# A change to a kernel

A Trainium2 kernel in raw Bass. Each change is traced through the code before it is run; then its result is given, and at the end why.

## The inputs

From the reference program:

~~~python
kernel_name = 'mk_metaformer_d1_conv_nchw256_r4_e692e5'
~~~

The reference program's inputs, by name, type and shape:

~~~text
x: float32 [16, 64, 32, 32]
L0_conv_w1: float32 [64, 64, 2, 3]
L0_conv_gamma1: float32 [64]
L0_conv_beta1: float32 [64]
L0_conv_mean1: float32 [64]
L0_conv_var1: float32 [64]
L0_conv_w2: float32 [64, 64, 2, 3]
L0_conv_gamma2: float32 [64]
L0_conv_beta2: float32 [64]
L0_conv_mean2: float32 [64]
L0_conv_var2: float32 [64]
L0_ffn_gate_w: float32 [64, 16]
L0_ffn_gate_b: float32 [16]
L0_ffn_w1: float32 [16, 64, 128]
L0_ffn_w2: float32 [16, 64, 128]
L0_ffn_w3: float32 [16, 128, 64]
~~~

## The kernel

This version passes the check below. Parts that the changes do not touch are left out, as marked.

~~~python
from contextlib import ExitStack
import concourse.bass as bass
from concourse import mybir
ALU = mybir.AluOpType
ACT = mybir.ActivationFunctionType
AX = mybir.AxisListType
F32 = mybir.dt.float32
F32R = mybir.dt.float32r
BF16 = mybir.dt.bfloat16
F16 = mybir.dt.float16
U32 = mybir.dt.uint32
I32 = mybir.dt.int32
P = 128
EPS_CONV_LN = 1e-6
EPS_TOKEN_LN = 1e-5
EPS_BN = 1e-5
MASKED = -3.0e38
LEAST_WEIGHT = 2.0 ** -30
EXPONENT_BITS = 0x7F800000
LINES = 20
PER_LINE = 4
def times(a, b):
    if a == 0 or b == 0:
        return 0
    return (0, 1, 2, 3)[1 + (a - 1 + b - 1) % 3]
def expert_on(line, place):
    if line >= 16:
        return 4 * (line - 16) + place
    return 4 * place + (times(line // 4, place) ^ (line % 4))
AT_WEIGHT, AT_TOKEN, ROW = 64, 68, 72
NOWHERE = 1 << 20
ROUNDER = 1.5 * 2.0 ** 30
def metaformer_kernel(nc, x, w1, gamma1, beta1, mean1, var1, w2, gamma2, beta2, mean2, var2,
                      gate_w, gate_b, ffn_w1, ffn_w2, ffn_w3, out):
    B, C, H, W = x.shape
    E, D, HID = ffn_w1.shape
    _, _, KH, KW = w1.shape
    HW = H * W
    PAIRS = B // 2
    CW = 512
    CH = HW // CW
    ROWS = CW // W
    TPC = CW // P
    TILES = 2 * CH * TPC
    TOKENS = B * HW
    PAGES = TOKENS // P + LINES - 1
    BY = 4
    GROUPS = -(-PAGES // BY)
    STRIDE = 2 * D
    PAYLOADS = 4
    LOADS = 8
    OUTS = 4
    LAG = 4
    SCALED = 2
    SOON = 24
    KNOWN = PAIRS - 2
    TAPS = [(i, j) for i in range(KH) for j in range(KW)]
# ... lines 58 to 60 left out
    pages = nc.dram_tensor("pages", [GROUPS * BY * P, ROW], F32, kind="Internal").ap()
    results = nc.dram_tensor("results", [TOKENS, D], F32, kind="Internal").ap()
    with ExitStack() as ctx:
        def sb(name, shape, dt):
            return ctx.enter_context(nc.sbuf_tensor(name, shape, dt))
        def bank(name, cols=CW):
            return ctx.enter_context(nc.psum_tensor(name, [P, cols], F32))
        def sem(name):
            return ctx.enter_context(nc.semaphore(name))
        ident = sb("ident", [P, P], F32)
# ... lines 71 to 111 left out
        largest = sb("largest", [P, 3], F32)
        largest_of = sb("largest_of", [3, 1], F32)
        largest_on = sb("largest_on", [3, 3], F32)
        three_ones = sb("three_ones", [3, P], F32)
        scales = sb("scales", [P, 2], F32)
        unscale = sb("unscale", [P, 2], F32)
# ... lines 118 to 208 left out
        small = bank("small")
# ... lines 210 to 213 left out
        gate_ps = small[:, 32:32 + TILES * E]
        largest_ps = small[:, 32 + TILES * E:CW]
        chosen_ps = lines[:, (TILES + 1) * LINES:(TILES + 1) * LINES + P].bitcast(BF16)
        count_ps = lines[:, 0:TILES * LINES].rearrange("p (t l) -> p t l", l=LINES)
# ... lines 218 to 224 left out
        taps_signed, taps_turned, bn_turned = sem("taps_signed"), sem("taps_turned"), sem("bn_turned")
        weights_made, hi_made, lo_made, reduced = sem("weights_made"), sem("hi_made"), sem("lo_made"), sem("reduced")
        spread_ready, roster_made, experts_set = sem("spread_ready"), sem("roster_made"), sem("experts_set")
        order_link, order_turned, order_made = sem("order_link"), sem("order_turned"), sem("order_made")
        centered, signed, squared, copied = sem("centered"), sem("signed"), sem("squared"), sem("copied")
# ... lines 230 to 238 left out
        var2_ready, var2_read, rstd2_ready = sem("var2_ready"), sem("var2_read"), sem("rstd2_ready")
# ... lines 240 to 256 left out
        PM_IDENT, PM_MEAN, PM_GATE, PM_TABLES, PM_BN = 3, 8, 11, 18, 19
        DM_CENTER, DM_ZEROS, DM_TWICE, DM_EPS, DM_ALL = 5, 8, 10, 12, 15
        WM_LARGEST, WM_SCALES = 4, 10
        block = ctx.enter_context(nc.Block())
        def cols(c):
            return slice(c * CW, (c + 1) * CW)
        def pages_of(g):
            return min(BY, PAGES - BY * g)
        def groups_of_pair(q):
            ahead = LINES if q < KNOWN - 1 else 0
            return min(GROUPS, -(-(TILES * (q + 1) + LINES - 1 + ahead) // BY))
        EARLY = PAIRS - 3
# ... lines 269 to 272 left out
            def load(q):
                if q >= 2:
                    sp.wait_ge(x2_ready, CH * (q - 1))
                sp.dma_start(x_in[q % 2][:, :], x_pairs[q]).then_inc(x_loaded[q % 2], 16)
# ... lines 277 to 293 left out
            def result_rows(q):
                return results[q * TILES * P:(q + 1) * TILES * P, :].rearrange("(p t) d -> p t d", t=TILES)
            def result_load(q):
                if q >= 4:
                    sp.wait_ge(back_ready, CH * (q - 3))
                sp.dma_start(result_in[q % 4], result_rows(q)).then_inc(result_loaded[q], 16)
            def result_store(q):
                sp.wait_ge(back_read, CH * (q + 1))
                sp.dma_start(out_pairs[q], out_sb[q % OUTS]).then_inc(stored[q % OUTS], 16)
# ... lines 303 to 326 left out
            def all_returned(groups):
                for i in range(LOADS):
                    sp.wait_ge(returned[i], 16 * sum(pages_of(g) for g in range(i, groups, LOADS)))
# ... lines 330 to 348 left out
        def _(pool):
            pool.memset(ident[:, :], 0.0).then_inc(pool_made, 1)
            pool.memset(mean_mat[:, :], 0.0).then_inc(pool_made, 1)
            pool.wait_ge(pool_made, 2)
            pool.affine_select(out=ident[:, :], in_=ident[:, :], compare_op=ALU.not_equal, fill=1.0,
                               base=0, pattern=[[-1, P]], channel_multiplier=1).then_inc(pool_made, 1)
            for half in range(2):
# ... lines 356 to 385 left out
            def scatter(q):
                pool.wait_ge(channels_ready, CH * (q + 1))
                pool.wait_ge(slots_ready, q + 1)
                for t in range(TILES):
                    pool.indirect_dma_start(
                        out=pages, out_offset=bass.IndirectOffsetOnAxis(ap=slot_int[q % PAYLOADS][:, t:t + 1], axis=0),
                        in_=payload[q % PAYLOADS][:, t, :], in_offset=None)\
                        .then_inc(scattered[q % PAYLOADS], 16)
# ... lines 394 to 407 left out
        def _(act):
# ... lines 409 to 420 left out
            def sign(c, q):
                act.wait_ge(centered, CH * q + c + 1)
                if q and c == 0:
                    act.wait_ge(conv1_ready, CH * q)
                act.activation(sign1[:, c * ROWS:(c + 1) * ROWS, 1:W + 1],
                               cen[c].rearrange("p (h w) -> p h w", w=W), ACT.Sign).then_inc(signed, 1)
            def square(c, q):
                if q == 1 and c == 0:
                    act.wait_ge(var_ready, 1)
                if q >= 2 and c == 0:
                    act.wait_ge(var2_ready, q - 1)
                act.activation(sq[:, cols(c)], cen[c], ACT.Square).then_inc(squared, 1)
            def copy(c, q):
                if q and c == 0:
                    act.wait_ge(x_ln_ready, CH * q)
                act.activation(xc[:, cols(c)], cen[c], ACT.Copy).then_inc(copied, 1)
            def root(n, q):
                if n == 1:
                    act.preload_act_table_set("natural_log_exp_and_others")
                act.wait_ge((var_ready, var2_ready)[n], q + 1)
                if q:
                    act.wait_ge((rstd_ready, rstd2_ready)[n], q)
                act.activation(log_var[:, n, :], var_ps[n], ACT.Ln, bias=both_eps[:, n:n + 1]).then_inc(log_made[n], 1)
                act.wait_ge(log_made[n], q + 1)
                act.activation(guess[:, n, :], log_var[:, n, :], ACT.Exp, scale=-0.5).then_inc(guessed[n], 1)
            def wide(c, q):
                act.wait_ge(rstd_ready, q + 1)
                if q:
                    act.wait_ge(norm_ready, CH * (q - 1) + c + 1)
                half = TILES // 2
                act.activation(rstd_wide[:, c * half:(c + 1) * half, :],
                               rstd[:, 0, c * half:(c + 1) * half].unsqueeze(2).to_broadcast([P, half, C]), ACT.Copy)\
                    .then_inc(widened, 1)
            def conv1(c, q):
                act.wait_ge(conv1_ready, CH * q + c + 1)
                act.activation(branch1[:, cols(c)], cv[c], ACT.Relu, scale=bn[:, 0, 0:1], bias=bn[:, 0, 1:2])\
                    .then_inc(relu1_ready, 1)
                act.wait_ge(relu1_ready, CH * q + c + 1)
                if q and c == 0:
                    act.wait_ge(conv2_ready, CH * q)
                act.activation(sign2[:, c * ROWS:(c + 1) * ROWS, 1:W + 1],
                               branch1[:, cols(c)].rearrange("p (h w) -> p h w", w=W), ACT.Sign)\
                    .then_inc(conv1_read, 1)
            def relu(c, q):
                act.wait_ge(conv2_read, CH * q + c + 1)
                act.activation(bn_sum[:, cols(c)], bn_sum[:, cols(c)], ACT.Relu, bias=bn[:, 1, 1:2])\
                    .then_inc(relu_ready, 1)
            def square2(c, q):
                act.wait_ge(centered2, CH * q + c + 1)
                if c == 0:
                    act.wait_ge(var_ready, min(q + 2, PAIRS))
                    if q == PAIRS - 1:
                        act.wait_ge(var2_ready, q)
                act.activation(sq[:, cols(c)], cen[c], ACT.Square).then_inc(squared2, 1)
            def copy2(c, q):
                if q and c == 0:
                    act.wait_ge(gate_ready, q)
                act.activation(xc2[:, cols(c)], cen[c], ACT.Copy).then_inc(copied2, 1)
            def gap_tangent(q):
                act.wait_ge(gap_ready, q + 1)
                if q:
                    act.wait_ge(weights_placed, q)
                act.activation(gap_tanh[:, :], gap[:, :], ACT.Tanh, scale=0.5).then_inc(gap_done, 1)
            def chosen_copy(q):
                act.wait_ge(chosen_turned, q + 1)
                if q:
                    act.wait_ge(counts_ready, q)
                act.activation(chosen_t[:, :, :].rearrange("p a n -> p (a n)"), chosen_ps, ACT.Square)\
                    .then_inc(chosen_read, 1)
            def make_hi(m):
                if m == 0:
                    act.wait_ge(blanked, 64)
                    act.wait_ge(up_in[0], 32)
                else:
                    act.wait_ge(weights_made, WM_SCALES)
                if m == 0:
                    act.activation(up_w[:, :, 0, :], up_raw[:, 0, :, :], ACT.Copy).then_inc(hi_made, 1)
                elif m == 1:
                    act.activation(up_w[:, :, 1, :], up_raw[:, 1, :, :], ACT.Copy, scale=scales[:, 0:1])\
                        .then_inc(hi_made, 1)
                else:
                    act.activation(down_w[:, :, 0:D], down_raw[:, :, :], ACT.Copy, scale=scales[:, 1:2])\
                        .then_inc(hi_made, 1)
            act.wait_ge(dve_made, DM_ZEROS)
            for t in range(PAIRS + 3):
                a, s, b, r = t, t - 1, t - 2, t - 3
                if 0 <= b < PAIRS:
                    for c in range(CH):
                        square2(c, b)
                    for c in range(CH):
                        copy2(c, b)
                if t == 1:
                    act.wait_ge(dve_made, DM_ALL)
                if 0 <= s < PAIRS:
                    for c in range(CH):
                        conv1(c, s)
                if 0 <= b < PAIRS:
                    root(1, b)
                if a < PAIRS:
                    for c in range(CH):
                        sign(c, a)
                    for c in range(CH):
                        square(c, a)
                    for c in range(CH):
                        copy(c, a)
                if t == 3:
                    make_hi(2)
                if r >= 0:
                    chosen_copy(r)
                if 0 <= s < PAIRS:
                    for c in range(CH):
                        relu(c, s)
                if a < PAIRS:
                    root(0, a)
                    for c in range(CH):
                        wide(c, a)
                if r >= 0:
                    gap_tangent(r)
                if t == 1:
                    make_hi(0)
                if t == 3:
                    make_hi(1)
            def rows_high(g):
                act.wait_ge(rows_turned, g + 1)
                if g >= 2:
                    act.wait_ge(up_ready, BY * (g - 1))
                width = pages_of(g) * P
                act.activation(xs_hi[g % 2][:, 0:width], small[:, 0:width], ACT.Copy).then_inc(xs_hi_ready, 1)
            def silu(n):
                act.wait_ge(up_ready, n + 1)
                if n >= 2:
                    act.wait_ge(hidden_done, n - 1)
                gates = up[n % 2][:, :].rearrange("p (j m h) -> p j m h", j=PER_LINE, m=2)[:, :, 0, :]
                act.activation(act_s[n % 2].rearrange("p (j h) -> p j h", j=PER_LINE), gates, ACT.Silu)\
                    .then_inc(silu_done, 1)
                g, k = n // BY, n % BY
                for j in range(SCALED):
                    last = act.activation(scaled[n % 2][:, j * HID:(j + 1) * HID],
                                          up[n % 2][:, (2 * j + 1) * HID:(2 * j + 2) * HID], ACT.Copy,
                                          scale=page_in[g % LOADS][:, k, D + AT_WEIGHT + j:D + AT_WEIGHT + j + 1])
                last.then_inc(scaled_done, 1)
            def hidden_high(n):
                act.wait_ge(hidden_turned, n + 1)
                if n >= 3:
                    act.wait_ge(down_done, n - 2)
                act.activation(hidden_hi[n % 3][:, :], turn[n % 2][:, :], ACT.Copy).then_inc(hi_done, 1)
            def low_copy(g):
                n = pages_of(g)
                act.wait_ge(down_done, BY * g + n)
                if g >= 2:
                    act.wait_ge(result_ready, g - 1)
                both = lines[:, :].rearrange("p (n a d) -> p n a d", n=BY, a=2)
                act.activation(low_sum[g % 2][:, 0:n, :], both[:, 0:n, 1, :], ACT.Copy).then_inc(low_read, 1)
            rows_high(0)
            for n in range(PAGES + LAG + 1):
# ... lines 576 to 579 left out
                if n < PAGES:
                    silu(n)
                if n % BY == 2 and n // BY + 1 < GROUPS:
                    rows_high(n // BY + 1)
            for q in range(EARLY, PAIRS):
# ... lines 585 to 588 left out
        def _(pe):
            def transpose_taps():
                pe.wait_ge(taps_signed, 2)
                turned_taps = turn[0][:, :].bitcast(BF16)
                for t in range(len(TAPS)):
                    last = pe.transpose(turned_taps[:, t * P:(t + 1) * P],
                                        conv_sign[:, t, :, :].rearrange("p a c -> p (a c)"), ident_b[:, :])
                last.then_inc(taps_turned, 1)
            def transpose_batch_norms():
                pe.wait_ge(dve_made, DM_TWICE)
                pe.transpose(turn[1][:, 0:8], bn_twice[:, :, :].rearrange("v a c -> v (a c)"), ident[0:8, 0:8])\
                    .then_inc(bn_turned, 1)
            def center(c, q):
                if c == 0:
                    pe.wait_ge(x_loaded[q % 2], 16 * (q // 2 + 1))
                if q == 1:
                    pe.wait_ge(copied, c + 1)
                if q >= 2:
                    pe.wait_ge(copied2, CH * (q - 2) + c + 1)
                for half in range(2):
                    at = slice(c * CW + half * CW // 2, c * CW + (half + 1) * CW // 2)
                    last = pe.matmul(cen[c][:, half * CW // 2:(half + 1) * CW // 2], center_mat[:, :],
                                     x_in[q % 2][:, at], start=True, stop=True)
                last.then_inc(centered, 1)
            def center2(c, q):
                pe.wait_ge(copied, CH * min(q + 1, PAIRS - 1) + c + 1)
                if q == PAIRS - 1:
                    pe.wait_ge(copied2, CH * (q - 1) + c + 1)
                pe.wait_ge(x2_ready, CH * q + c + 1)
                for half in range(2):
                    at = slice(c * CW + half * CW // 2, c * CW + (half + 1) * CW // 2)
                    last = pe.matmul(cen[c][:, half * CW // 2:(half + 1) * CW // 2], center_mat[:, :],
                                     x2[:, q, at], start=True, stop=True)
                last.then_inc(centered2, 1)
            def conv(which, c, q):
                if which == 0:
                    if c == 0:
                        pe.wait_ge(signed, CH * (q + 1) + 1)
                    if q:
                        pe.wait_ge(conv2_read, CH * (q - 1) + c + 1)
                else:
                    pe.wait_ge(conv1_read, CH * (q + 1))
                image = (sign1, sign2)[which]
                for t, (i, j) in enumerate(TAPS):
                    last = pe.matmul(cv[c], conv_w[:, which, t, :],
                                     image[:, c * ROWS + i:(c + 1) * ROWS + i, j:j + W],
                                     start=(t == 0), stop=(t == len(TAPS) - 1))
                last.then_inc((conv1_ready, conv2_ready)[which], 1)
            def variance(n, q):
                pe.wait_ge((squared, squared2)[n], CH * (q + 1))
                if n == 0 and q >= 2:
                    pe.wait_ge(gate_read, q - 1)
                if n == 0 and q == 1:
                    pe.wait_ge(var_read, 1)
                if n == 1:
                    pe.wait_ge(var_read, min(q + 2, PAIRS))
                    if q == PAIRS - 1:
                        pe.wait_ge(gate_read, q)
                for j in range(TILES // 2):
                    last = pe.matmul(var_ps[n][:, 2 * j:2 * j + 2], sq[:, j * P:(j + 1) * P], mean_col[:, :],
                                     start=True, stop=True)
                last.then_inc((var_ready, var2_ready)[n], 1)
            def norm(c, q):
                pe.wait_ge(widened, CH * q + c + 1)
                if q == 1:
                    pe.wait_ge(x_ln_ready, c + 1)
                if q >= 2:
                    pe.wait_ge(channels_ready, CH * (q - 2) + c + 1)
                for t in range(TPC):
                    j = c * TPC + t
                    last = pe.transpose(turn[c][:, t * P:(t + 1) * P],
                                        rstd_wide[:, 2 * j:2 * j + 2, :].rearrange("p a c -> p (a c)"), ident[:, :])
                last.then_inc(norm_ready, 1)
            def turn_channels(c, q):
                pe.wait_ge(copied2, CH * q + c + 1)
                pe.wait_ge(x_ln_ready, CH * min(q + 1, PAIRS - 1) + c + 1)
                if q == PAIRS - 1:
                    pe.wait_ge(channels_ready, CH * (q - 1) + c + 1)
                for t in range(TPC):
                    j = c * TPC + t
                    last = pe.transpose(turn[c][:, t * P:(t + 1) * P], xc2[:, j * P:(j + 1) * P], ident[:, :])
                last.then_inc(turned_ready, 1)
            def gate(q):
                pe.wait_ge(var2_read, q + 1)
                for j in range(TILES // 2):
                    last = pe.matmul(gate_ps[:, j * 2 * E:(j + 1) * 2 * E], xc2[:, j * P:(j + 1) * P],
                                     gate_mat[:, :, :].rearrange("p a e -> p (a e)"), start=True, stop=True)
                last.then_inc(gate_ready, 1)
            def turn_chosen(q):
                pe.wait_ge(chosen_ready, q + 1)
                if q:
                    pe.wait_ge(slots_ready, q)
                for half in range(2):
                    last = pe.transpose(chosen_ps[:, half * P:(half + 1) * P],
                                        chosen[:, half * 8:(half + 1) * 8, :].rearrange("p t e -> p (t e)"),
                                        ident_b[:, :])
                last.then_inc(chosen_turned, 1)
            def count(q):
                pe.wait_ge(chosen_read, q + 1)
                for half in range(2):
                    last = pe.matmul(lines[:, half * 8 * LINES:(half + 1) * 8 * LINES], chosen_t[:, half, :],
                                     incident[:, :, :].rearrange("p t l -> p (t l)"), start=True, stop=True)
                last.then_inc(counts_ready, 1)
            def rank(q):
                pe.wait_ge(hot_ready, q + 1)
                pe.matmul(rank_ps, upper_b[:, :], line_hot[:, :, :], start=True, stop=False, skip_group_check=True)
                pe.matmul(rank_ps, ident_b[:, :], left_b[:, :].unsqueeze(1).to_broadcast([P, TILES + 1, LINES]),
                          start=False, stop=False, skip_group_check=True)
                for s in range(1, TILES + 1):
                    last = pe.matmul(rank_ps[:, s:TILES + 1, :], ones_b[:, :], line_hot[:, 0:TILES + 1 - s, :],
                                     start=False, stop=(s == TILES), skip_group_check=True)
                last.then_inc(ranks_ready, 1)
            pe.wait_ge(dve_made, DM_CENTER)
            for t in range(PAIRS + 3):
                a, s, b, r = t, t - 1, t - 2, t - 3
                if 0 <= s < PAIRS:
                    if s == 0:
                        pe.wait_ge(weights_made, 1)
                    for c in range(CH):
                        conv(0, c, s)
                        if t == 3 and c == 0:
                            pe.wait_ge(spread_ready, 2)
                            pe.matmul(largest_ps[:, P:P + 3], three_ones[:, :], largest_on[:, :], start=True, stop=True)\
                                .then_inc(reduced, 1)
                if 0 <= b < PAIRS:
                    if t == 3:
                        pe.wait_ge(weights_made, WM_LARGEST + 1)
                    variance(1, b)
                    for c in range(CH):
                        turn_channels(c, b)
                if a < PAIRS:
                    for c in range(CH):
                        center(c, a)
                    if a == 0:
                        transpose_taps()
                        transpose_batch_norms()
                if 0 <= s < PAIRS:
                    for c in range(CH):
                        conv(1, c, s)
                if 0 <= b < PAIRS:
                    if b == 0:
                        pe.wait_ge(gate_in, 48)
                    gate(b)
                if r >= 0:
                    turn_chosen(r)
                if a < PAIRS:
                    if a == 0:
                        pe.wait_ge(pool_made, PM_GATE)
                        pe.wait_ge(dve_made, DM_TWICE + 1)
                        pe.wait_ge(weights_made, 1)
                    variance(0, a)
                if r >= 0:
                    if r == 0:
                        pe.wait_ge(tables_made, 12)
                    count(r)
                if 0 <= s < PAIRS:
                    for c in range(CH):
                        center2(c, s)
                if a < PAIRS:
                    for c in range(CH):
                        norm(c, a)
                if r >= 0:
                    rank(r)
                if t == PAIRS + 1:
                    pe.wait_ge(order_link, 18)
                    pe.transpose(largest_ps[0:2, 0:P], page_at[:, :], ident[:, :]).then_inc(order_turned, 1)
                if t == 2:
                    pe.wait_ge(weights_made, WM_LARGEST)
                    pe.transpose(largest_ps[0:3, 0:P], largest[:, :], ident[:, :]).then_inc(reduced, 1)
            def turn_rows(g):
                pe.wait_ge(page_loaded[g % LOADS], 32 * (BY * (g // LOADS) + pages_of(g)))
                if g:
                    pe.wait_ge(xs_ready, g)
                for k in range(pages_of(g)):
                    last = pe.transpose(small[:, k * P:(k + 1) * P], page_in[g % LOADS][:, k, 0:2 * D], ident[:, :])
                last.then_inc(rows_turned, 1)
            def experts_of(n):
                _, values = nc.values_load_multi_w_load_instructions(
                    roster[n % P:n % P + 1, n // P, :],
                    engines=[mybir.EngineType.PE], min_val=0, max_val=(E - 1) * STRIDE,
                    skip_runtime_bounds_check_because="the offsets are sums of one of a line's experts and zeros")
                return values
            def up_product(n, experts):
                g, k = n // BY, n % BY
                if k == 0:
                    pe.wait_ge(xs_ready, g + 1)
                if n >= 2:
                    pe.wait_ge(hidden_done, n - 1)
                weights = up_w[:, :, :, :].rearrange("p e m h -> p (e m h)")
                for j, e in enumerate(experts):
                    target = up[n % 2][:, 2 * j * HID:2 * (j + 1) * HID]
                    pe.matmul(target, xs_hi[g % 2][:, k * P:(k + 1) * P], weights[:, bass.ds(e * 2, 2 * HID)],
                              start=True, stop=False)
                    last = pe.matmul(target, xs_lo[g % 2][:, k * P:(k + 1) * P], weights[:, bass.ds(e * 2, 2 * HID)],
                                     start=False, stop=True)
                last.then_inc(up_ready, 1)
            def turn_hidden(n):
                if n + 2 >= PAGES:
                    pe.wait_ge(hidden_done, n + 1)
                if n >= 2:
                    pe.wait_ge(lo_done, n - 1)
                if n + 1 in back_step:
                    q, c = back_step[n + 1]
                    pe.wait_ge(back_read, CH * q + c + 1)
                for j in range(PER_LINE):
                    last = pe.transpose(turn[n % 2][:, j * P:(j + 1) * P], hidden[n % 3][:, j * P:(j + 1) * P],
                                        ident[:, :])
                last.then_inc(hidden_turned, 1)
            def down_product(n, experts):
                if n + 2 >= PAGES:
                    pe.wait_ge(lo_done, n + 1)
                g, k = n // BY, n % BY
                if k == 0 and g:
                    pe.wait_ge(result_ready, g)
                weights = down_w[:, :, :].rearrange("p e w -> p (e w)")
                at = k * 2 * D
                for j, e in enumerate(experts):
                    pe.matmul(lines[:, at:at + 2 * D], hidden_hi[n % 3][:, j * P:(j + 1) * P],
                              weights[:, bass.ds(e, 2 * D)], start=(j == 0), stop=False, skip_group_check=True)
                    last = pe.matmul(lines[:, at:at + D], hidden_lo[n % 3][:, j * P:(j + 1) * P],
                                     weights[:, bass.ds(e, D)], start=False, stop=(j == PER_LINE - 1),
                                     skip_group_check=True)
                last.then_inc(down_done, 1)
            def turn_back(c, q, target):
                pe.wait_ge(result_loaded[q] if q < PAIRS - 1 else last_loaded[c], 16)
                for t in range(TPC):
                    j = c * TPC + t
                    last = pe.transpose(target[:, t * P:(t + 1) * P],
                                        result_in[q % 4][:, 2 * j:2 * j + 2, :].rearrange("p a d -> p (a d)"),
                                        ident[:, :])
                last.then_inc(back_ready, 1)
            turn_rows(0)
# ... lines 821 to 823 left out
            for n in range(PAGES + LAG):
                if n < PAGES:
                    up_product(n, experts[n])
                if n % BY == 1 and n // BY + 1 < GROUPS:
                    turn_rows(n // BY + 1)
                if 0 <= n - 2 < PAGES:
# ... lines 830 to 844 left out
        def _(dve):
# ... lines 846 to 849 left out
            dve.wait_ge(pool_made, PM_MEAN - 1)
            dve.tensor_copy(ident_b[:, :], ident[:, :]).then_inc(dve_made, 1)
            dve.tensor_tensor(center_mat[:, :], ident[:, :], mean_mat[:, :], ALU.subtract).then_inc(dve_made, 1)
            for n, eps in enumerate((EPS_CONV_LN, EPS_TOKEN_LN)):
                dve.memset(both_eps[:, n:n + 1], eps).then_inc(dve_made, 1)
# ... lines 855 to 878 left out
            def place_taps():
                dve.wait_ge(taps_turned, 1)
                dve.wait_ge(dve_made, DM_ZEROS)
                turned_taps = turn[0][:, :].bitcast(BF16)[:, 0:len(TAPS) * P]
                turned_taps = turned_taps.rearrange("p (t k o) -> p t k o", t=len(TAPS), k=2)
                for half in range(2):
                    rows = slice(half * C, (half + 1) * C)
                    for k in range(2):
                        last = dve.tensor_copy(conv_w[rows, k, :, rows], turned_taps[rows, :, k, :])
                last.then_inc(weights_made, 1)
            def make_tables():
                dve.wait_ge(pool_made, PM_TABLES)
# ... lines 891 to 904 left out
                dve.memset(all_one[:, :], 1.0)
                dve.memset(three_ones[:, :], 1.0)
                for i in range(PAYLOADS):
                    dve.memset(payload[i][:, :, AT_TOKEN + 1:ROW], 0.0)
# ... lines 909 to 948 left out
            def find_largest(m):
                if m < 2:
                    dve.wait_ge(up_in[m], 32)
                    source = up_raw[:, m, :, :].rearrange("p e h -> p (e h)")
                else:
                    dve.wait_ge(down_in, 16)
                    source = down_raw[:, :, :].rearrange("p e d -> p (e d)")
                dve.tensor_reduce(largest[:, m:m + 1], source, AX.X, ALU.max, apply_absolute_value=True)\
                    .then_inc(weights_made, 1)
            def spread_largest():
                dve.wait_ge(reduced, 1)
                dve.tensor_reduce(largest_of[:, :], largest_ps[0:3, 0:P], AX.X, ALU.max).then_inc(spread_ready, 1)
                dve.wait_ge(spread_ready, 1)
                dve.tensor_scalar(largest_on[:, :], ident[0:3, 0:3], largest_of[:, 0:1], None, ALU.mult)\
                    .then_inc(spread_ready, 1)
            def scale_weights():
                def then(ins, count):
                    ins.then_inc(weights_made, 1)
                    dve.wait_ge(weights_made, count)
                dve.wait_ge(reduced, 2)
                then(dve.tensor_scalar(largest[:, :], largest_ps[:, P:P + 3], LEAST_WEIGHT, None, ALU.max), 5)
                then(dve.tensor_tensor(largest[:, 1:2], largest[:, 0:1], largest[:, 1:2], ALU.mult), 6)
                then(dve.reciprocal(scales[:, :], largest[:, 1:3]), 7)
                then(dve.tensor_scalar(scales[:, 0:1], scales[:, 0:1], 2.0 ** 14 / D ** 2, None, ALU.mult), 8)
                then(dve.tensor_scalar(scales[:, 1:2], scales[:, 1:2], 2.0 ** 14, None, ALU.mult), 9)
                then(dve.tensor_scalar(scales[:, :].bitcast(U32), scales[:, :].bitcast(U32), EXPONENT_BITS, None,
                                       ALU.bitwise_and), 10)
                then(dve.scalar_tensor_tensor(out=unscale[:, 0:1], in0=scales[:, 0:1], scalar=2.0, in1=scales[:, 1:2],
                                              op0=ALU.mult, op1=ALU.mult), 11)
                dve.reciprocal(unscale[:, 1:2], unscale[:, 0:1]).then_inc(weights_made, 1)
            def make_low(m):
                dve.wait_ge(hi_made, (1, 3, 2)[m])
                if m == 0:
                    dve.tensor_tensor(up_w[D:P, :, 0, :], up_raw[D:P, 0, :, :], up_w[D:P, :, 0, :].bitcast(F32),
                                      ALU.subtract).then_inc(lo_made, 1)
                elif m == 1:
                    dve.scalar_tensor_tensor(out=up_w[D:P, :, 1, :], in0=up_raw[D:P, 1, :, :], scalar=scales[D:P, 0:1],
                                             in1=up_w[D:P, :, 1, :].bitcast(F32), op0=ALU.mult, op1=ALU.subtract)\
                        .then_inc(lo_made, 1)
                else:
                    dve.scalar_tensor_tensor(out=down_w[:, :, D:2 * D], in0=down_raw[:, :, :], scalar=scales[:, 1:2],
                                             in1=down_w[:, :, 0:D], op0=ALU.mult, op1=ALU.subtract).then_inc(lo_made, 1)
            links = 0
            def then(ins):
                nonlocal links
                links += 1
                ins.then_inc(route_link, 1)
            def settled(back=0):
                dve.wait_ge(route_link, links - back)
            def spread(a, n):
                return a.unsqueeze(2).to_broadcast([P, TILES, n])
            def x_norm(c, q):
                dve.wait_ge(norm_ready, CH * q + c + 1)
                dve.wait_ge(copied, CH * q + c + 1)
                dve.tensor_tensor(x_ln[:, cols(c)], turn[c][:, :], xc[:, cols(c)], ALU.mult).then_inc(x_ln_ready, 1)
            def conv2(c, q):
                dve.wait_ge(conv2_ready, CH * q + c + 1)
                dve.wait_ge(x_ln_ready, CH * q + c + 1)
                dve.scalar_tensor_tensor(out=bn_sum[:, cols(c)], in0=cv[c], scalar=bn[:, 1, 0:1],
                                         in1=x_ln[:, cols(c)], op0=ALU.mult, op1=ALU.add).then_inc(conv2_read, 1)
            def residual(c, q):
                dve.wait_ge(relu_ready, CH * q + c + 1)
                dve.tensor_tensor(x2[:, q, cols(c)], x_in[q % 2][:, cols(c)], bn_sum[:, cols(c)], ALU.add)\
                    .then_inc(x2_ready, 1)
            def newton(n, q):
                dve.wait_ge(guessed[n], q + 1)
                if n == 0 and q:
                    dve.wait_ge(widened, CH * q)
                eps = (EPS_CONV_LN, EPS_TOKEN_LN)[n]
                dve.scalar_tensor_tensor(out=slack[:, n, :], in0=guess[:, n, :], scalar=-0.5, in1=guess[:, n, :],
                                         op0=ALU.mult, op1=ALU.mult).then_inc(refined[n], 1)
                dve.wait_ge(refined[n], q + 1)
                dve.scalar_tensor_tensor(out=slack[:, n, :], in0=var_ps[n], scalar=eps, in1=slack[:, n, :],
                                         op0=ALU.add, op1=ALU.mult).then_inc((var_read, var2_read)[n], 1)
                dve.wait_ge((var_read, var2_read)[n], q + 1)
                dve.scalar_tensor_tensor(out=rstd[:, n, :], in0=slack[:, n, :], scalar=1.5, in1=guess[:, n, :],
                                         op0=ALU.add, op1=ALU.mult).then_inc((rstd_ready, rstd2_ready)[n], 1)
            def channels(c, q):
                dve.wait_ge(turned_ready, CH * q + c + 1)
                dve.wait_ge(rstd2_ready, q + 1)
                if c == 0 and q >= PAYLOADS:
                    dve.wait_ge(scattered[q % PAYLOADS], 16 * TILES * (q // PAYLOADS))
                half = slice(c * TILES // 2, (c + 1) * TILES // 2)
                dve.tensor_tensor(payload[q % PAYLOADS][:, half, 0:C],
                                  turn[c][:, :].rearrange("p (t d) -> p t d", d=C),
                                  rstd[:, 1, half].unsqueeze(2).to_broadcast([P, TILES // 2, C]), ALU.mult)\
                    .then_inc(channels_ready, 1)
            def ranks():
                return first_rank[:, :].unsqueeze(1).to_broadcast([P, TILES, E])
# ... lines 1038 to 1051 left out
            def score(q):
                dve.wait_ge(gate_ready, q + 1)
                dve.wait_ge(rstd2_ready, q + 1)
                dve.tensor_tensor(logits[:, :, :], gate_ps.rearrange("p (t e) -> p t e", e=E),
                                  spread(rstd[:, 1, :], E), ALU.mult).then_inc(gate_read, 1)
                dve.wait_ge(gate_read, q + 1)
                then(dve.tensor_tensor(logits[:, :, :], logits[:, :, :],
                                       gate_bias[:, :].unsqueeze(1).to_broadcast([P, TILES, E]), ALU.add))
            def first_choice():
                settled()
                top_one(0, pick1)
                then(dve.scalar_tensor_tensor(out=logits[:, :, :], in0=pick1[:, :, :], scalar=MASKED,
                                              in1=logits[:, :, :], op0=ALU.mult, op1=ALU.add))
            def second_choice(q):
                settled()
                if q:
                    dve.wait_ge(chosen_turned, q)
                top_one(1, pick2)
                dve.tensor_tensor(chosen[:, :, :], pick1[:, :, :], pick2[:, :, :], ALU.subtract).then_inc(chosen_ready, 1)
            def places(q):
                dve.wait_ge(chosen_ready, q + 1)
                signed_points = chosen[:, :, :].rearrange("p t (x y) -> p t x y", y=4)
                then(dve.tensor_reduce(by_x[:, :, :], signed_points, AX.X, ALU.add))
                then(dve.tensor_reduce(by_y[:, :, :], signed_points.rearrange("p t x y -> p t y x"), AX.X, ALU.add))
            def find_line(q):
                dve.wait_ge(counts_ready, q + 1)
                if q:
                    dve.wait_ge(ranks_ready, q)
                dve.tensor_scalar(line_hot[:, 0:TILES, :], count_ps, 1.5, None, ALU.is_ge).then_inc(hot_ready, 1)
            def line_parts(q):
                rows = payload[q % PAYLOADS]
                dve.wait_ge(hot_ready, q + 1)
                then(dve.tensor_reduce(upright[:, :], line_hot[:, 0:TILES, 16:LINES], AX.X, ALU.max))
                settled()
                then(dve.copy_predicated(by_x[:, :, :], spread(upright[:, :].bitcast(U32), PER_LINE), by_y[:, :, :]))
                if q >= PAYLOADS:
                    dve.wait_ge(scattered[q % PAYLOADS], 16 * TILES * (q // PAYLOADS))
                    then(dve.tensor_scalar(rows[:, :, AT_TOKEN:AT_TOKEN + 1].bitcast(I32), token_int[:, :].unsqueeze(2),
                                           q * TILES * P, None, ALU.add))
            def weights(q):
                dve.wait_ge(gap_done, q + 1)
                settled()
                then(dve.tensor_tensor(sided[:, :, :], by_x[:, :, :], spread(gap_tanh[:, :], PER_LINE), ALU.add))
                settled()
                dve.tensor_tensor(payload[q % PAYLOADS][:, :, AT_WEIGHT:AT_WEIGHT + PER_LINE], sided[:, :, :],
                                  by_x[:, :, :], ALU.mult).then_inc(weights_placed, 1)
            def slots(q):
                def each(a):
                    return a[:, :].unsqueeze(1).to_broadcast([P, TILES, LINES])
                rank, total = rank_ps[:, 0:TILES, :], rank_ps[:, TILES, :]
                was, now = begun[q % 2], begun[(q + 1) % 2]
                was_rows, now_rows = begun_rows[q % 2], begun_rows[(q + 1) % 2]
                at = LINES * q
                dve.wait_ge(ranks_ready, q + 1)
                then(dve.tensor_scalar(rounded_up[:, :], total, (P - 1) / 2, ROUNDER, ALU.add, ALU.add))
                then(dve.tensor_scalar(rounded[:, :], total, -(P - 1) / 2, ROUNDER, ALU.add, ALU.add))
                settled(1)
                then(dve.scalar_tensor_tensor(out=added[:, :], in0=rounded_up[:, :], scalar=ROUNDER,
                                              in1=was_rows[:, :], op0=ALU.subtract, op1=ALU.subtract))
                settled(1)
                then(dve.tensor_scalar(full[:, :], rounded[:, :], ROUNDER, None, ALU.subtract))
                settled(1)
                then(dve.tensor_tensor_scan(out=opened[:, at + 1:at + 1 + LINES], data0=all_one[:, :], data1=added[:, :],
                                            initial=opened[:, at:at + 1], op0=ALU.mult, op1=ALU.add))
                settled(1)
                then(dve.tensor_tensor(left_b[:, :], total, full[:, :], ALU.subtract))
                settled(1)
                then(dve.tensor_tensor(offset[:, :], opened[:, at:at + LINES], was_rows[:, :], ALU.subtract))
                then(dve.tensor_tensor(now_rows[:, :], rounded_up[:, :], rounded[:, :], ALU.subtract))
                settled(1)
                then(dve.tensor_tensor(back[:, :], base[:, :], offset[:, :], ALU.subtract))
                then(dve.tensor_scalar(now[:, :], left_b[:, :], 0.0, None, ALU.is_gt))
                settled(1)
                then(dve.tensor_tensor(back[:, :], back[:, :], was[:, :], ALU.mult))
                then(dve.tensor_tensor(base_new[:, :], offset[:, :], full[:, :], ALU.add))
                settled(1)
                then(dve.scalar_tensor_tensor(out=rank_old[:, :, :], in0=rank, scalar=float(P), in1=each(back),
                                              op0=ALU.is_lt, op1=ALU.mult))
                then(dve.scalar_tensor_tensor(out=base_old[:, :], in0=total, scalar=float(P), in1=back[:, :],
                                              op0=ALU.is_lt, op1=ALU.mult))
                settled(1)
                then(dve.tensor_tensor(rank_old[:, :, :], rank_old[:, :, :], rank, ALU.add))
                settled(1)
                then(dve.tensor_tensor(base[:, :], base_old[:, :], base_new[:, :], ALU.add))
                settled(1)
                then(dve.tensor_tensor(rank_old[:, :, :], rank_old[:, :, :], each(offset), ALU.add))
                settled()
                then(dve.tensor_tensor(rank_old[:, :, :], rank_old[:, :, :], line_hot[:, 0:TILES, :], ALU.mult))
                settled()
                then(dve.tensor_reduce(slot[:, :], rank_old[:, :, :], AX.X, ALU.add))
                if q >= PAYLOADS:
                    dve.wait_ge(scattered[q % PAYLOADS], 16 * TILES * (q // PAYLOADS))
                settled()
                dve.tensor_copy(slot_int[q % PAYLOADS][:, :], slot[:, :]).then_inc(slots_ready, 1)
            def order_pages():
                steps = 1
                def then(ins):
                    nonlocal steps
                    steps += 1
                    ins.then_inc(order_link, 1)
                def settled(back=0):
                    dve.wait_ge(order_link, steps - back)
                def both(a):
                    return a[:, :].unsqueeze(1).to_broadcast([P, 2, LINES])
                def lines_of(a):
                    return a[:, :].unsqueeze(2).to_broadcast([P, 2, LINES])
# ... lines 1158 to 1192 left out
            def order_rows():
                dve.wait_ge(order_turned, 1)
                dve.tensor_copy(order[:, :], largest_ps[0:2, 0:P]).then_inc(order_made, 1)
            def make_roster():
                def step(ins, count):
                    ins.then_inc(roster_made, 1)
                    dve.wait_ge(roster_made, count)
# ... lines 1200 to 1214 left out
                                             on_page[:, h, :].unsqueeze(1).to_broadcast([P, PER_LINE, LINES]),
                                             expert_of[:, :, :], ALU.mult)
                step(last, 6)
                step(dve.tensor_reduce(roster_f[:, :, :], expert_on_page[:, :, :, :], AX.X, ALU.add), 7)
                step(dve.tensor_copy(roster[:, :, :], roster_f[:, :, :]), 8)
            def rows_low(g):
                width = pages_of(g) * P
                dve.wait_ge(xs_hi_ready, g + 1)
                dve.tensor_tensor(xs_lo[g % 2][:, 0:width], small[:, 0:width], xs_hi[g % 2][:, 0:width].bitcast(F32),
                                  ALU.subtract).then_inc(xs_ready, 1)
            batch_norms(0)
            place_taps()
            batch_norms(1)
            batch_norms(2)
            for t in range(PAIRS + 4):
                a, s, b, r, z = t, t - 1, t - 2, t - 3, t - 4
                if z >= 0:
                    weights(z)
                if 0 <= r < PAIRS:
                    first_choice()
                if z >= 0:
                    slots(z)
                if t == PAIRS + 2:
                    order_rows()
                if t == 3:
                    spread_largest()
                    scale_weights()
                if 0 <= b < PAIRS:
                    newton(1, b)
                if 0 <= r < PAIRS:
                    second_choice(r)
                if 0 <= b < PAIRS:
                    for c in range(CH):
                        channels(c, b)
                    if t == 2:
                        find_largest(1)
                        find_largest(2)
                    score(b)
                if 0 <= r < PAIRS:
                    places(r)
                if 0 <= s < PAIRS:
                    for c in range(CH):
                        conv2(c, s)
                    for c in range(CH):
                        residual(c, s)
                if a < PAIRS:
                    newton(0, a)
                if 0 <= r < PAIRS:
                    find_line(r)
                    line_parts(r)
                if a < PAIRS:
                    for c in range(CH):
                        x_norm(c, a)
                if t == 1:
                    find_largest(0)
                    make_low(0)
                if t == PAIRS + 1:
                    make_low(2)
                    make_low(1)
                if t == 0:
                    make_tables()
                    more_tables()
                if z == KNOWN - 1:
                    order_pages()
            rows_low(0)
            make_roster()
            def hide(n):
                g, k = n // BY, n % BY
                if n >= 3:
                    dve.wait_ge(hidden_turned, n - 2)
                values = up[n % 2][:, :].rearrange("p (j m h) -> p j m h", j=PER_LINE, m=2)[:, :, 1, :]
                dve.wait_ge(silu_done, n + 1)
                for j in range(SCALED, PER_LINE):
                    at = slice(j * HID, (j + 1) * HID)
                    dve.scalar_tensor_tensor(
                        out=hidden[n % 3][:, at], in0=values[:, j, :],
                        scalar=page_in[g % LOADS][:, k, D + AT_WEIGHT + j:D + AT_WEIGHT + j + 1],
                        in1=act_s[n % 2][:, at], op0=ALU.mult, op1=ALU.mult)
# ... lines 1293 to 1295 left out
            def hidden_low(n):
                dve.wait_ge(hi_done, n + 1)
                dve.tensor_tensor(hidden_lo[n % 3][:, :], turn[n % 2][:, :], hidden_hi[n % 3][:, :], ALU.subtract)\
                    .then_inc(lo_done, 1)
            def add_halves(g):
                n = pages_of(g)
                dve.wait_ge(low_read, g + 1)
                if g >= LOADS:
                    dve.wait_ge(returned[g % LOADS], 16 * BY * (g // LOADS))
                both = lines[:, :].rearrange("p (n a d) -> p n a d", n=BY, a=2)
                dve.tensor_tensor(result[g % LOADS][:, 0:n, :], both[:, 0:n, 0, :], low_sum[g % 2][:, 0:n, :],
                                  ALU.add).then_inc(result_ready, 1)
            def add_input(c, q, source):
                dve.wait_ge(back_ready, CH * q + c + 1)
                if c == 0 and q >= OUTS:
                    dve.wait_ge(stored[q % OUTS], 16 * (q // OUTS))
                dve.scalar_tensor_tensor(out=out_sb[q % OUTS][:, cols(c)], in0=source, scalar=unscale[:, 1:2],
                                         in1=x2[:, q, cols(c)], op0=ALU.mult, op1=ALU.add).then_inc(back_read, 1)
            for n in range(PAGES + LAG + 1):
# ... lines 1315 to 1320 left out
                if n in back_step:
                    q, c = back_step[n]
                    add_input(c, q, turn[(n - 1) % 2][:, :])
                if n % BY == 2 and n // BY + 1 < GROUPS:
                    rows_low(n // BY + 1)
            for q in range(EARLY, PAIRS):
                for c in range(CH):
                    add_input(c, q, up[q % 2][:, cols(c)])
_INS = ["x", "L0_conv_w1", "L0_conv_gamma1", "L0_conv_beta1", "L0_conv_mean1", "L0_conv_var1",
        "L0_conv_w2", "L0_conv_gamma2", "L0_conv_beta2", "L0_conv_mean2", "L0_conv_var2",
        "L0_ffn_gate_w", "L0_ffn_gate_b", "L0_ffn_w1", "L0_ffn_w2", "L0_ffn_w3"]
def kernel(**inputs):
# ... lines 1333 to 1338 left out
    for name in _INS:
        a = _np.ascontiguousarray(inputs[name])
        arrays[f"in_{name}"] = a
        args.append(nc.dram_tensor(f"in_{name}", a.shape, _mybir.dt.from_np(a.dtype), kind="ExternalInput").ap())
    shape = arrays["in_x"].shape
    args.append(nc.dram_tensor("out_0", shape, _mybir.dt.float32, kind="ExternalOutput").ap())
# ... lines 1345 to 1348 left out
~~~

## The check

Each version is built for the chip and then run in the instruction-level simulator with its race detector on. The run must end, and the outputs must be finite and agree with the reference within bounds. A version can fail by a data race, a semaphore race, a deadlock, NaN or inf, wrong values, a read of memory that it has not written, or a refusal by the build. The simulator fills memory that was never written with NaN and refuses most reads of bytes that still belong to an earlier tile.

## Change 1, to the kernel above

~~~diff
--- before.py
+++ after.py
@@ -509,13 +509,13 @@
                         square2(c, b)
                     for c in range(CH):
                         copy2(c, b)
+                if 0 <= b < PAIRS:
+                    root(1, b)
                 if t == 1:
                     act.wait_ge(dve_made, DM_ALL)
                 if 0 <= s < PAIRS:
                     for c in range(CH):
                         conv1(c, s)
-                if 0 <= b < PAIRS:
-                    root(1, b)
                 if a < PAIRS:
                     for c in range(CH):
                         sign(c, a)
@@ -523,7 +523,7 @@
                         square(c, a)
                     for c in range(CH):
                         copy(c, a)
-                if t == 3:
+                if t == 4:
                     make_hi(2)
                 if r >= 0:
                     chosen_copy(r)
@@ -538,7 +538,7 @@
                     gap_tangent(r)
                 if t == 1:
                     make_hi(0)
-                if t == 3:
+                if t == 4:
                     make_hi(1)
             def rows_high(g):
                 act.wait_ge(rows_turned, g + 1)
@@ -701,19 +701,16 @@
             pe.wait_ge(dve_made, DM_CENTER)
             for t in range(PAIRS + 3):
                 a, s, b, r = t, t - 1, t - 2, t - 3
+                if 0 <= b < PAIRS:
+                    if t == 4:
+                        pe.wait_ge(weights_made, WM_LARGEST + 1)
+                    variance(1, b)
                 if 0 <= s < PAIRS:
                     if s == 0:
                         pe.wait_ge(weights_made, 1)
                     for c in range(CH):
                         conv(0, c, s)
-                        if t == 3 and c == 0:
-                            pe.wait_ge(spread_ready, 2)
-                            pe.matmul(largest_ps[:, P:P + 3], three_ones[:, :], largest_on[:, :], start=True, stop=True)\
-                                .then_inc(reduced, 1)
                 if 0 <= b < PAIRS:
-                    if t == 3:
-                        pe.wait_ge(weights_made, WM_LARGEST + 1)
-                    variance(1, b)
                     for c in range(CH):
                         turn_channels(c, b)
                 if a < PAIRS:
@@ -722,13 +719,13 @@
                     if a == 0:
                         transpose_taps()
                         transpose_batch_norms()
-                if 0 <= s < PAIRS:
-                    for c in range(CH):
-                        conv(1, c, s)
                 if 0 <= b < PAIRS:
                     if b == 0:
                         pe.wait_ge(gate_in, 48)
                     gate(b)
+                if 0 <= s < PAIRS:
+                    for c in range(CH):
+                        conv(1, c, s)
                 if r >= 0:
                     turn_chosen(r)
                 if a < PAIRS:
@@ -742,11 +739,12 @@
                         pe.wait_ge(tables_made, 12)
                     count(r)
                 if 0 <= s < PAIRS:
-                    for c in range(CH):
-                        center2(c, s)
+                    center2(0, s)
                 if a < PAIRS:
                     for c in range(CH):
                         norm(c, a)
+                if 0 <= s < PAIRS:
+                    center2(1, s)
                 if r >= 0:
                     rank(r)
                 if t == PAIRS + 1:
@@ -755,6 +753,10 @@
                 if t == 2:
                     pe.wait_ge(weights_made, WM_LARGEST)
                     pe.transpose(largest_ps[0:3, 0:P], largest[:, :], ident[:, :]).then_inc(reduced, 1)
+                if t == 3:
+                    pe.wait_ge(spread_ready, 2)
+                    pe.matmul(largest_ps[:, P:P + 3], three_ones[:, :], largest_on[:, :], start=True, stop=True)\
+                        .then_inc(reduced, 1)
             def turn_rows(g):
                 pe.wait_ge(page_loaded[g % LOADS], 32 * (BY * (g // LOADS) + pages_of(g)))
                 if g:
@@ -1238,7 +1240,6 @@
                     order_rows()
                 if t == 3:
                     spread_largest()
-                    scale_weights()
                 if 0 <= b < PAIRS:
                     newton(1, b)
                 if 0 <= r < PAIRS:
@@ -1265,6 +1266,8 @@
                 if a < PAIRS:
                     for c in range(CH):
                         x_norm(c, a)
+                if t == 3:
+                    scale_weights()
                 if t == 1:
                     find_largest(0)
                     make_low(0)
~~~

### Trace

1. The hunks, in order.
 - ACT: `root(1, b)` moves ahead of `conv1(c, s)`. It reads `var_ps[1]` and uses `var2_ready`, `log_made[1]`, `guessed[1]`.
 - ACT: `make_hi(2)` and `make_hi(1)` move from t == 3 to t == 4 (`weights_made`, `hi_made`).
 - PE: `variance(1, b)` moves ahead of `conv(0, c, s)`. Its wait on `weights_made` for `WM_LARGEST + 1` moves from t == 3 to t == 4. The `largest_on` matmul leaves the conv loop.
 - PE: `gate(b)` moves ahead of `conv(1, c, s)`.
 - PE: `center2(1, s)` moves behind `norm`.
 - PE: the `largest_on` matmul returns at the end of t == 3, after `rank`.
 - DVE: `scale_weights()` moves from the start of t == 3 to a point after `x_norm`.

2. ACT `root(1, b)`: can it block? It waits `var2_ready >= q + 1`, met by `variance(1, b)`, now the first PE work of the trip. That needs `squared2 >= CH*(q+1)` from `square2`, which ACT issues earlier in the trip, and `var_read >= min(q+2, PAIRS)`, which at b = t-2 means `newton(0, t-1)` of the previous trip. `square2` needs `centered2` from the previous trip's `center2` and `var_ready` from its `variance(0, ...)`. No wait points forward, so the moved root closes without a cycle.

3. `make_hi` at t == 4 waits `weights_made` for `WM_SCALES` = 10. The count is place_taps 1, `find_largest(0)` 2 at t = 1, `find_largest(1)` and `(2)` 3 and 4 at t = 2, then `scale_weights` 5 to 11 at the end of DVE's t = 3. The copies' order is still 0, 2, 1, which matches `(1, 3, 2)[m]` in `make_low`, called at t == PAIRS + 1. ACT at t = 4 needs DVE's t = 3, and DVE's t = 3 does not need ACT's t = 4. Closed.

4. Which bank holds the small results? `gate_ps = small[:, 32:32 + TILES * E]` and `largest_ps = small[:, 32 + TILES * E:CW]` are in one `bank("small")` of 512 fp32 columns, 2 KiB. The definition of `var_ps` is left out. The 32 columns before `gate_ps` fit two sets of 16, and the removed guard at t == 3 stood directly before a `var_ps[1]` write. The waits also agree: `variance(0, q)` waits `gate_read >= q - 1` although `gate_ps` has other columns, and `gate` waits `var2_read` before it writes. Those waits make sense for a shared bank.

5. PE's order around t = 2 and t = 3. At the end of t == 2, PE issues `pe.transpose(largest_ps[0:3, 0:P], largest[:, :], ident[:, :]).then_inc(reduced, 1)`. DVE reads that in `spread_largest` at its t == 3: `dve.wait_ge(reduced, 1)`, then a `tensor_reduce` over `largest_ps[0:3, 0:P]`, which sets `spread_ready` to 1. Before the change, the next PE write to the bank, `variance(1, 1)`, waited `weights_made >= 5`, an increment that follows this read in DVE order. What makes `variance(1, 1)` wait for it now?

6. With q = 1 at t = 3, `variance(1, 1)` waits:
 - `squared2 >= 4`, from ACT's `square2(0, 1)` and `square2(1, 1)`. Those wait `centered2 >= 3` and `4`, from `center2(., 1)` in PE's t = 2, and `var_ready >= 3`, from `variance(0, 2)` in PE's t = 2.
 - `var_read >= 3`, from `newton(0, 2)` in DVE's t = 2, ahead of `x_norm(., 2)` and of `spread_largest`.
 - The `t == 4` wait does not apply.
 None depends on `spread_ready` or on any DVE work at or after `spread_largest`. ACT reaches `square2(., 1)` after its t = 2 work, whose DVE dependencies also lie before t = 3.

7. Is there a reverse order, the variance write complete before the reduce? `spread_largest` waits only `reduced >= 1`, set before `variance(1, 1)` is issued. `newton(1, 1)` does wait for the variance through `guessed[1]`, but it follows `spread_largest`. So neither access waits for the other. After `reduced`, DVE may still be in `x_norm` or `first_choice` while PE starts the variance matmuls; either may come first or both may run together.

8. Do they collide, with different columns? The variance matmuls write 128 partitions, including quadrant 0; the reduce reads partitions 0 to 2, also quadrant 0, of the same bank. The PSUM page of the Trainium skill states that two engines on the same bank and 32-partition quadrant collide even at disjoint columns, that a TensorE write against a VectorE read raises an error, and that nothing arbitrates. This is an unordered PSUM bank conflict. `root(1, 1)` on ACT, reading `var_ps[1]`, has the same lack of order against the reduce.

9. The matmul at the end of t == 3: could it hit a reader of `small`? It follows `norm(., 3)`, which waits `widened`; `wide` waits `rstd_ready >= 4`, behind `newton(0, 3)` and its `var_read`. `score(1)`, with its own wait on `gate_read`, and `newton(1, 1)` lie earlier on DVE, and `root(0, 3)` lies before `guessed`. All readers are ordered. The next PE write to the bank, `variance(1, 2)` at t = 4, waits `weights_made >= 5`, set by the read of `largest_ps[:, P:P + 3]`. This guard is sound, but it comes too late for `variance(1, 1)`.

10. Deadlock in late `scale_weights`? It waits `reduced >= 2`; PE's matmul needs `spread_ready >= 2` (start of DVE's t = 3) and the completed queue before it: `rank(0)` needs `hot_ready >= 1` from `find_line(0)`, ahead of `x_norm`. No cycle.

11. `gate(b)` before `conv(1, s)`: gate waits `var2_read`, from `newton(1, b)`, which precedes `conv2` on DVE. `conv(1)` still waits `conv1_read >= CH*(q+1)`. `variance(0, a)` still follows gate and waits `gate_read >= a - 1`, the score of the same trip. Closed.

12. `center2(1, s)` after `norm`: it waits `copied` for pair t and `x2_ready` for pair s. Both come before `newton(0, a)` finishes or from ACT's earlier copies, and norm writes `turn`. `square2` reads `cen` in the next trip. Closed.

13. Elsewhere `variance(1, b)` at the head is guarded: `var_read >= t` puts it after `score(t-3)`, and at b = PAIRS-1 `gate_read >= PAIRS-1` does so. Only t = 3 is open.

14. The waits form no cycle and the values survive in disjoint columns, so the fault met first should be the race detector's: PE's `variance(1, 1)` against DVE's `tensor_reduce` of `largest_ps[0:3, 0:P]` in bank `small`, unordered on every schedule. The forecast is a data race of the PSUM bank kind, with the unseen `var_ps` line the main uncertainty.

Verdict before the run: it fails with a data race (chance of passing: 8 in 100).

### Result

The version failed with a data race.

~~~text
PsumBankConflict: PSUM bank conflict (core 0): DVE READ(small) and the earlier PE WRITE(small) both use PSUM bank 6, partitions 0-31, and nothing orders them: the earlier instruction is PE instruction #156 and engine DVE is only synchronized with PE instructions through #148.
Prior Instruction I-4555 :  PE Matmult out=[dt.float32@small_set+30:[[512, 128], [1, 2]]] in=[dt.float32@mean_col_set:[[2, 128], [1, 2]], dt.float32@sq_set+896:[[1024, 128], [1, 128]]] start_tensor_calc=True stop_tensor_calc=True tile_size=(128, 128) tile_position=(0, 0)  update:S[var2_ready]++1
Current Instruction I-15189 : DVE TensorReduce wait:S[reduced]>=1 out=[dt.float32@largest_of_set:[[1, 3], [1, 1]]] in=[dt.float32@small_set+288:[[512, 3], [1, 128]]] op=AluOpType.max axis=AxisListType.X  update:S[spread_ready]++1
~~~

## Trying a fix

Steps 5 to 8 found this fault: PE #156, `variance(1, 1)` on `small`, is unordered against the `reduced` >= 1 reduce in bank 6; DVE is synchronized only through #148. The repair is to make that write wait for `spread_ready` >= 1, the reduce's own increment.

~~~diff
--- before.py
+++ after.py
@@ -705,4 +705,6 @@
                     if t == 4:
                         pe.wait_ge(weights_made, WM_LARGEST + 1)
+                    if t == 3:
+                        pe.wait_ge(spread_ready, 1)
                     variance(1, b)
                 if 0 <= s < PAIRS:
~~~

The wait puts `variance(1, 1)`, and through `var2_ready` also `root(1, 1)`, after the reduce. It closes no cycle: `spread_largest` follows only DVE work of t == 2 and `first_choice`, which need no PE work of t == 3. The increment to 2 is ordered after the one to 1, so the semaphore stays sound. The later matmul keeps its wait for 2, and `variance(1, 2)` waits for its read. The remaining risk is a conflict through left-out lines. Chance of passing: 90 in 100.

The patched version passed the check.

The run confirms that the wait removes the reported conflict and closes no cycle; it was not run on a chip. The patch cures the fault and keeps every hunk of the change. PE work from `variance(1, 1)` on at t == 3, `conv(0, c, 2)` included, now waits for the reduce. The value 1 is the least that orders the write; a wait for 2 also orders it.

## Why change 1 failed

Rule, from the PSUM page of the Trainium skill: two engines may not use one bank and quadrant at once, even at disjoint columns. A chip overlapping them would raise `PSUM_COLLISION` and could read wrong data (not run).

Before the change two waits kept the write behind the reduce: the `largest_on` product's wait for `spread_ready` 2, inside the conv loop ahead of `variance(1, 1)`, and the `if t == 3:` wait for `WM_LARGEST + 1`. The change puts the first behind that write and moves the second to t == 4.

The trace in hindsight. The forecast was right; steps 5 to 8 decided it. Step 3 is false in "5 to 11": `scale_weights` makes eight increments, 5 to 12, the last from `dve.reciprocal(unscale[:, 1:2], ...)`; the wait for 10 is unaffected. Its "called at t == PAIRS + 1" holds for `make_low(2)` and `make_low(1)` only; `make_low(0)` is called at t == 1. Step 5 is false in calling `variance(1, 1)` the next PE write to the bank before the change: the `largest_on` product came first. Step 14's "the values survive in disjoint columns" does not hold on a chip: the PSUM page says colliding readers mostly get wrong data. Step 4 inferred the bank of `var_ps` from columns and waits, since its definition is left out; `small_set+30` settles it for `var_ps[1]`. The second hazard in step 8, `root(1, 1)` against the reduce, is absent from the patched version, since `var2_ready` now follows the `spread_ready` wait.

To carry over. When a change moves an access to a shared PSUM bank, or a wait that guards one, list the accesses of the other engines to the same bank and partition quadrant, one-time uses included. Check that waits order each such pair, in either direction, whatever columns each uses.
